# A change to a kernel

A Trainium2 kernel in raw Bass. Each change is traced through the code before it is run; then its result is given, and at the end why.

## The inputs

From the reference program:

~~~python
kernel_name = 'mk_decoder_postln_d2_seqx_r8_e5da28'
~~~

The reference program's inputs, by name, type and shape:

~~~text
x: float32 [4, 512, 128]
ctx_1024: float32 [4, 154, 128]
mask_BxS2_ik1: int32 [4, 154]
L0_attn_qkv_weight: float32 [384, 128]
L0_attn_qkv_weight_mask: float32 [384, 128]
L0_attn_out_weight: float32 [128, 128]
L0_attn_out_weight_mask: float32 [128, 128]
L0_attn_out_bias: float32 [128]
L0_attn_out_bias_mask: float32 [128]
L0_xattn_ln1_g: float32 [128]
L0_xattn_ln1_b: float32 [128]
L0_xattn_ln2_g: float32 [128]
L0_xattn_ln2_b: float32 [128]
L0_xattn_Wq: float32 [128, 1024]
L0_xattn_Wkv: float32 [128, 2048]
L0_xattn_Wo: float32 [1024, 128]
L0_ffn_router_w: float32 [16, 128]
L0_ffn_router_bias: float32 [16]
L0_ffn_up_proj: float32 [16, 128, 64]
L0_ffn_gate_proj: float32 [16, 128, 64]
L0_ffn_down_proj: float32 [16, 64, 128]
L0_ffn_sh_gate: float32 [128, 128]
L0_ffn_sh_up: float32 [128, 128]
L0_ffn_sh_down: float32 [128, 128]
L1_attn_Wq: float32 [128, 1024]
L1_attn_Wk: float32 [128, 1024]
L1_attn_Wv: float32 [128, 1024]
L1_attn_Wbeta: float32 [128, 16]
L1_attn_b_beta: float32 [16]
L1_attn_Wout: float32 [1024, 128]
L1_xattn_Wx: float32 [128, 128]
L1_xattn_bx: float32 [128]
L1_xattn_Wy: float32 [128, 128]
L1_xattn_by: float32 [128]
L1_xattn_Wv: float32 [128, 128]
L1_xattn_bv: float32 [128]
L1_ffn_Wr: float32 [8, 128]
L1_ffn_W1: float32 [8, 128, 512]
L1_ffn_b1: float32 [8, 512]
L1_ffn_Wo: float32 [512, 128]
L1_ffn_bo: float32 [128]
L1_ffn_gamma: float32 [128]
L1_ffn_beta: float32 [128]
~~~

## The kernel

This version passes the check below. Parts that the changes do not touch are left out, as marked.

~~~python
from contextlib import ExitStack
import numpy as np
import concourse.bass as bass
from concourse import mybir
F32 = mybir.dt.float32
F16 = mybir.dt.float16
I32 = mybir.dt.int32
U32 = mybir.dt.uint32
ALU = mybir.AluOpType
ACT = mybir.ActivationFunctionType
AX = mybir.AxisListType.X
NB, T, D, TC = 4, 512, 128, 154
NK = TC + T
SEL = 1024.0
NT = NB * T // 128
SB0 = 16512
ARENA0 = SB0 + 4 * 4992
MAGIC = 0x5F3759DF
SHARED = {
    "e_km": ("a_qk", 32), "e_kp": ("a_hi", 32), "e_vm": ("a_st", 32), "e_vp": ("a_vp", 4), "e_qm": ("a_v", 4),
    "e_q": ("a_mt", 128), "e_sm": ("a_mx", 128), "e_mx": ("a_mg", 16), "e_ng": ("a_mrow", 16), "e_mt": ("a_q2", 16),
    "e_row": ("a_sc", 128), "e_st": ("a_ex", 128), "e_ex": ("a_ot", 4), "e_pv": ("a_tt", 4), "e_add": ("a_gate", 2),
# ... lines 23 to 26 left out
def weave(*streams):
    live = [[g, n, 0] for g, n in streams]
    while live:
        s = min(live, key=lambda s: (s[2] + 1) / s[1])
        s[2] += 1
        if next(s[0], StopIteration) is StopIteration:
            live.remove(s)
def part(gen, n):
    for _ in range(n):
        if next(gen, StopIteration) is StopIteration:
            return
        yield
def later(n, gen):
    for _ in range(n):
        yield
    yield from gen
def run(gen):
    for _ in gen:
        pass
def bc(a, n):
    return a.unsqueeze(2).broadcast_to([a.shape[0], a.shape[1], n])
class Lane:
    def __init__(self, e, sem, name):
        self.e, self.sem, self.name, self.n, self.passed = e, sem, name, 0, {}
    def wait_ge(self, name, value):
        if value > 0 and self.passed.get(name, 0) < value:
            self.passed[name] = value
            self.e.wait_ge(self.sem(name), value + SHARED.get(name, ("", 0))[1])
    def step(self):
        self.n += 1
        return self.sem(self.name), 1
    def wait_own(self):
        self.wait_ge(self.name, self.n)
class Ring:
    until, bank = {}, {}
    def __init__(self, size, base=0):
        self.size, self.base, self.at = size, base, 0
    def take(self, t, key, n, name, value):
        if self.at + n > self.size:
            self.at = 0
        b = self.base + self.at
        self.at = (self.at + n) % self.size
        for i in range(b, b + n):
            if i in self.until:
                t.wait_ge(*self.until[i])
            self.until[i] = (name, value)
        self.bank[key] = b
        return b
class Room:
    def __init__(self, nc, word):
        self.nc, self.word = nc, word
    def take(self, name, words, dt=F32, parts=128):
        n = words * (2 if dt == F16 else 1)
        t = self.nc.alloc_sbuf_tensor_at(name, [parts, n], dt, offset=ARENA0 + 4 * self.word, align_bytes=4)
        self.word += words
        assert self.word <= 48128, (name, self.word)
        return t[:]
def build(nc, io, phases=6):
    with ExitStack() as ctx:
        sems = {}
        def sem(name):
            name = SHARED.get(name, (name, 0))[0]
            if name not in sems:
                sems[name] = ctx.enter_context(nc.semaphore(name))
            return sems[name]
        PS = ctx.enter_context(nc.psum_tensor("ps", [128, 8, 512], F32))
        def at(name, shape, dt, word):
            return nc.alloc_sbuf_tensor_at(name, shape, dt, offset=SB0 + 4 * word)
        X = at("X", [128, NT, 128], F32, 0)
        XT = at("XT", [128, NB * T], F32, 2048)
# ... lines 97 to 104 left out
        def xb(b):
            return X[:, 4 * b:4 * b + 4, :]
        def cols(b):
            return slice(T * b, T * b + T)
        def mm(e, out, lhsT, rhs, start=True, stop=True):
            return e.matmul(out, lhsT, rhs, start=start, stop=stop, skip_group_check=True)
        def copy(e, out, a):
            return e.activation(out, a, ACT.Copy)
        def stt(e, out, a, s, b, op0, op1):
            return e.scalar_tensor_tensor(out=out, in0=a, scalar=s, in1=b, op0=op0, op1=op1)
        def dma(e, name, out, in_):
            e.dma_start(out, in_).then_inc(sem(name), 16)
# ... lines 117 to 157 left out
        def transpose4(e, bk, src):
            for j in range(4):
                last = e.transpose(PS[:, bk, 128 * j:128 * j + 128], src[:, j, :], ident[:])
            return last
        def turn_tensor(t, s, b, banks=ring):
            bk = banks.take(t, ("turn", s, b), 1, "xt_" + s, b + 1)
            t.wait_ge("xr_" + s, b + 1)
            transpose4(t.e, bk, xb(b)).then_inc(sem("tp_" + s), 1)
        def turn_scalar(a, s, b):
            a.wait_ge("tp_" + s, b + 1)
            copy(a.e, XT[:, cols(b)], PS[:, bank["turn", s, b], :]).then_inc(sem("xt_" + s), 1)
        def add_vector(v, b, bk, done):
            v.e.tensor_tensor(xb(b), xb(b), PS[:, bk, :].rearrange("p (a b) -> p a b", a=4), ALU.add).then_inc(sem(done), 1)
# ... lines 171 to 186 left out
        ACC, AUX = 7, 6
        aux = Ring(1, 6)
        NG = 4 * NB
        def a_load_sync(s):
            e = s.e
            dma(e, "ld_wm", a_wm, io["qkv_m"])
            dma(e, "ld_wm", a_w, io["qkv_w"])
            dma(e, "ld_xt0", XT[:, cols(0)], io["x_T"][:, cols(0)])
            dma(e, "ld_cst", a_cst, io["a_cst"])
            dma(e, "ld_id", ident[:], io["ident"])
            dma(e, "ld_x", X[:], io["x_tm"])
            for b in range(1, NB):
                dma(e, f"ld_xt{b}", XT[:, cols(b)], io["x_T"][:, cols(b)])
            for o, i in ((a_wo, "ow"), (a_wom, "om"), (a_bo[0:1], "ob"), (a_bom[0:1], "obm")):
                dma(e, "ld_w0", o, io[i])
# ... lines 202 to 214 left out
        def a_load_out_vector(v):
            e = v.e
            gate = 1.5 * 2.0 ** -24
            v.wait_ge("ld_w0", 64)
            e.tensor_scalar(a_wom, a_wom, gate, None, ALU.is_gt)
            e.tensor_scalar(a_bom[0:1], a_bom[0:1], gate, None, ALU.is_gt).then_inc(*v.step())
            v.wait_own()
            e.tensor_tensor(a_wo, a_wo, a_wom, ALU.mult)
            e.tensor_tensor(a_bo[0:1], a_bo[0:1], a_bom[0:1], ALU.mult).then_inc(sem("a_gate"), 1)
        def a_clear_gpsimd(p):
            for i in range(2):
                p.wait_ge("a_vz", 2 * i)
                p.e.memset(a_VA[i], 0.0).then_inc(sem("a_vz"), 1)
                p.wait_ge("a_vz", 2 * i + 1)
                p.e.memset(a_VA[i][:, :, :, 8:9], 1.0).then_inc(sem("a_vz"), 1)
        def a_project_tensor(t, G, k):
            b, g = G // 4, G % 4
            t.wait_ge("a_gate", 1)
            t.wait_ge(f"ld_xt{b}", 16)
            bk = aux.take(t, ("aqk", G, k), 1, "a_st", 2 * G + k + 1)
            mm(t.e, PS[:, bk, :], a_w[:, 512 * k + 128 * g:512 * k + 128 * g + 128], XT[:, cols(b)]).then_inc(sem("a_qk"), 1)
        def a_project_scalar(a, G, k):
            a.wait_ge("ld_cst", 16)
            a.wait_ge("a_qk", 2 * G + k + 1)
            a.wait_ge("a_st", 2 * G + k - 1)
            if k == 0:
                last = copy(a.e, a_HI[k], PS[:, AUX, :])
            else:
                last = a.e.activation(a_HI[k], PS[:, AUX, :], ACT.Identity, bias=a_cst[:, 2:3])
            last.then_inc(sem("a_hi"), 1)
        def a_project_vector(v, G, k):
            out = (a_QS, a_KS)[k][G % 4]
            v.wait_ge("ld_cst", 16)
            v.wait_ge("a_hi", 2 * G + k + 1)
            v.wait_ge("a_sc", 8 * (G - 3))
            stt(v.e, out, a_HI[k], a_cst[:, k:k + 1], PS[:, AUX, :], ALU.mult, ALU.add).then_inc(sem("a_st"), 1)
        def a_values_tensor(t, b):
            bk = aux.take(t, ("av", b), 1, "a_v", b + 1)
            for c in range(4):
                last = mm(t.e, PS[:, bk, 128 * c:128 * c + 128], XT[:, T * b + 128 * c:T * b + 128 * c + 128], a_w[:, 1024:1152])
            last.then_inc(sem("a_vp"), 1)
        def a_values_scalar(a, b):
            a.wait_ge("a_vp", b + 1)
            a.wait_ge("a_vz", 2 * (b % 2) + 2)
            a.wait_ge("a_pv", 16 * (b - 1))
            copy(a.e, a_VA[b % 2][:, :, :, 0:8],
                 PS[:, AUX, :].rearrange("p (c h x) -> p c h x", c=4, h=16)).then_inc(sem("a_v"), 1)
        def a_max_tensor(t, G, s):
            hp, q, n = s // 4, s % 4, 8 * G + s
            bk = ring.take(t, ("amx", n), 2, "a_mx", n + 1)
            t.wait_ge("a_st", 2 * G + 2)
            for k in range(2):
                r = slice(32 * (2 * hp + k), 32 * (2 * hp + k) + 32)
                last = mm(t.e, PS[:, bk + k, :], a_QS[G % 4][r, 128 * q:128 * q + 128], a_KS[G % 4][r, :])
            last.then_inc(sem("a_mt"), 1)
        def a_max_vector(v, G, s):
            hp, q, n = s // 4, s % 4, 8 * G + s
            bk = bank["amx", n]
            v.wait_ge("a_mt", n + 1)
            v.wait_ge("a_mz", 1)
            v.wait_ge("a_mg", G - 1)
            out = a_MX[G % 2][:, q, :].rearrange("p (h r) -> p h r", h=4)[:, 2 * hp:2 * hp + 2, 0]
            v.e.tensor_reduce(out, PS[:, bk:bk + 2, :], AX, ALU.max).then_inc(sem("a_mx"), 1)
        def a_row_tensor(t, G):
            bk = aux.take(t, ("am", G), 1, "a_mrow", G + 1)
            t.wait_ge("id16", 1)
            t.wait_ge("a_mx", 8 * G + 8)
            for q in range(4):
                last = mm(t.e, PS[:, bk, 128 * q:128 * q + 128], a_MX[G % 2][:, q, :], ident16[:])
            last.then_inc(sem("a_mg"), 1)
        def a_row_scalar(a, G):
            a.wait_ge("a_mg", G + 1)
            a.wait_ge("a_q2", G - 1)
            copy(a.e, a_MR[G % 2], PS[:, AUX, :]).then_inc(sem("a_mrow"), 1)
        def a_row_gpsimd(p, G):
            p.wait_ge("a_vz", 4)
            p.wait_ge("a_mrow", G + 1)
            p.wait_ge("a_q2", G)
            p.e.tensor_tensor(a_QS[G % 4], a_QS[G % 4], a_MR[G % 2], ALU.add).then_inc(sem("a_q2"), 1)
        def a_score_tensor(t, G, s):
            c, hp, n = s // 2, s % 2, 8 * G + s
            bk = ring.take(t, ("as", n), 2, "a_ex", n + 1)
            t.wait_ge("a_q2", G + 1)
            for k in range(2):
                r = slice(32 * (2 * hp + k), 32 * (2 * hp + k) + 32)
                last = mm(t.e, PS[:, bk + k, :], a_KS[G % 4][r, 128 * c:128 * c + 128], a_QS[G % 4][r, :])
            last.then_inc(sem("a_sc"), 1)
        def a_score_scalar(a, G, s):
            c, hp, n = s // 2, s % 2, 8 * G + s
            bk = bank["as", n]
            a.wait_ge("a_sc", n + 1)
            a.wait_ge("a_pv", 4 * (G - 1) + c + 1)
            a.e.activation(a_E[c][:, 2 * hp:2 * hp + 2, :], PS[:, bk:bk + 2, :], ACT.Exp, scale=float(D) ** -0.5).then_inc(sem("a_ex"), 1)
        def a_pv_tensor(t, G, c):
            b, g = G // 4, G % 4
            t.wait_ge("a_ex", 8 * G + 2 * c + 2)
            t.wait_ge("a_v", b + 1)
            if c == 0:
                t.wait_ge("a_oc", G)
            for k in range(4):
                last = mm(t.e, PS[32 * k:32 * k + 32, ACC, :], a_VA[b % 2][:, c, 4 * g + k, :], a_E[c][:, k, :],
                          start=(c == 0), stop=(c == 3))
            last.then_inc(sem("a_pv"), 1)
        def a_take_scalar(a, G):
            a.wait_ge("a_pv", 4 * G + 4)
            a.wait_ge("a_sl", G - 1)
            copy(a.e, a_O[G % 2], PS[:, ACC, :]).then_inc(sem("a_oc"), 1)
        def a_den_tensor(t, G):
            bk = aux.take(t, ("ad", G), 1, "a_on", G + 1)
            t.wait_ge("a_oc", G + 1)
            transpose4(t.e, bk, a_O[G % 2].rearrange("p (q n) -> p q n", q=4)).then_inc(sem("a_sl"), 1)
        def a_den_vector(v, G):
            b, g = G // 4, G % 4
            ps = PS[:, AUX, :].rearrange("p (q h x) -> p q h x", q=4, h=4)
            rc = a_rec[:, 16 * (G % 2):16 * (G % 2) + 16].rearrange("p (q h) -> p q h", q=4)
            v.wait_ge("a_sl", G + 1)
            v.e.reciprocal(rc, ps[:, :, :, 8]).then_inc(*v.step())
            v.wait_own()
            v.wait_ge("a_tt", b - 1)
            out = a_oq[b % 2].rearrange("p q (h x) -> p q h x", x=8)[:, :, 4 * g:4 * g + 4, :]
            v.e.tensor_tensor(out, ps[:, :, :, 0:8], rc.unsqueeze(3).broadcast_to([128, 4, 4, 8]), ALU.mult).then_inc(sem("a_on"), 1)
        def a_out_tensor(t, b):
# ... lines 337 to 344 left out
            for j in range(4):
                o = PS[:, bk, 128 * j:128 * j + 128]
                mm(e, o, a_oT[b % 2][:, 128 * j:128 * j + 128], a_wo, stop=False)
                last = mm(e, o, ones[0:1, :], a_bo[0:1], start=False)
            last.then_inc(sem("a_out"), 1)
            for _ in range(3):
                yield
        def a_out_scalar(a, b):
            a.wait_ge("a_tt", b + 1)
            a.wait_ge("a_out", b - 1)
            copy(a.e, a_oT[b % 2], PS[:, AUX, :]).then_inc(sem("a_ot"), 1)
            for _ in range(4):
                yield
        def a_out_vector(v, b):
            yield
            v.wait_ge("a_out", b + 1)
            v.wait_ge("ld_x", 16)
            add_vector(v, b, AUX, "a_add")
            v.wait_ge("a_add", b + 1)
            yield from normalize(v, xb(b), 1e-5, "xr_A")
        def a_side_tensor(t):
            for b in range(NB - 1):
                yield from a_out_tensor(t, b)
                yield from later(2, ())
                turn_tensor(t, "A", b)
                yield from later(26 if b < NB - 2 else 1, ())
            for k in range(5):
                yield from b_keys_tensor(t, k)
        def a_side_scalar(a):
            for b in range(NB - 1):
                yield from a_out_scalar(a, b)
                yield from later(2, ())
                turn_scalar(a, "A", b)
                yield from later(26 if b < NB - 2 else 1, ())
        def a_side_vector(v):
            for b in range(NB - 1):
                yield from a_out_vector(v, b)
                yield from later(2, ())
                yield from later(26 if b < NB - 2 else 1, ())
            for k in range(5):
                yield from b_keys_vector(v, k)
        def a_tensor(t):
            t.wait_ge("ld_id", 16)
            for k in range(2):
                a_project_tensor(t, 0, k)
            side = a_side_tensor(t)
            for p in range(NG + 2):
                G = p - 2
                for s in range(8):
                    if p < NG:
                        a_max_tensor(t, p, s)
                    if G >= 0:
                        a_score_tensor(t, G, s)
                        if s % 2 and s > 1:
                            a_pv_tensor(t, G, s // 2 - 1)
                        if s == 1 and G:
                            a_pv_tensor(t, G - 1, 3)
                        if s == 5 and G:
                            a_den_tensor(t, G - 1)
                    if s in (0, 2) and p + 1 < NG:
                        a_project_tensor(t, p + 1, s // 2)
                    if s == 4 and 0 < p <= NG:
                        a_row_tensor(t, p - 1)
                    if s == 7 and p < NG and p % 4 == 0:
                        a_values_tensor(t, p // 4)
                    if 8 * p + s >= 62:
                        next(side, None)
            a_pv_tensor(t, NG - 1, 3)
            a_den_tensor(t, NG - 1)
            run(side)
        def a_scalar(a):
            for k in range(2):
                a_project_scalar(a, 0, k)
            side = a_side_scalar(a)
            for p in range(NG + 2):
                G = p - 2
                for s in range(8):
                    if G >= 0:
                        a_score_scalar(a, G, s)
                        if s == 2 and G:
                            a_take_scalar(a, G - 1)
                    if s in (0, 2) and p + 1 < NG:
                        a_project_scalar(a, p + 1, s // 2)
                    if s == 4 and 0 < p <= NG:
                        a_row_scalar(a, p - 1)
                    if s == 7 and p < NG and p % 4 == 0:
                        a_values_scalar(a, p // 4)
                    if 8 * p + s >= 62:
                        next(side, None)
            a_take_scalar(a, NG - 1)
            run(side)
        def a_vector(v):
            a_load_vector(v)
            for k in range(2):
                a_project_vector(v, 0, k)
            side = a_side_vector(v)
            for p in range(NG + 2):
                G = p - 2
                for s in range(8):
                    if p < NG:
                        a_max_vector(v, p, s)
                    if p == 1 and s == 7:
                        a_load_out_vector(v)
                    if s == 6 and G > 0:
                        a_den_vector(v, G - 1)
                    if s in (1, 3) and p + 1 < NG:
                        a_project_vector(v, p + 1, s // 2)
                    if 8 * p + s >= 62:
                        next(side, None)
            a_den_vector(v, NG - 1)
            run(side)
        def a_gpsimd(p):
            a_clear_gpsimd(p)
            for G in range(NG):
                a_row_gpsimd(p, G)
        def a_sync(s):
            a_load_sync(s)
            b_load_sync(s)
        A_TAIL = 13
        def a_tail_tensor(t):
            yield from a_out_tensor(t, NB - 1)
            for _ in range(4):
                yield
            turn_tensor(t, "A", NB - 1, ringP)
            yield from b_keys_tensor(t, 5, ringP)
        def a_tail_scalar(a):
            yield from a_out_scalar(a, NB - 1)
            for _ in range(4):
                yield
            turn_scalar(a, "A", NB - 1)
            yield from later(5, ())
        def a_tail_vector(v):
            yield from a_out_vector(v, NB - 1)
            for _ in range(4):
                yield
            yield from b_keys_vector(v, 5)
        NKP = NK + 6
        NU = 4 * NB
        r0 = Room(nc, 0)
        b_wq, b_wk, b_wv = (r0.take(n, 1024) for n in ("b_wq", "b_wk", "b_wv"))
        b_wo = r0.take("b_wo", 1024).rearrange("p (a n) -> p a n", a=8)
        b_ln = r0.take("b_ln", 4)
        b_sel = r0.take("b_sel", 512, F16).rearrange("p (a n) -> p a n", a=8)
        c_sel = r0.take("c_sel", 512, F16).rearrange("p (a n) -> p a n", a=8)
        b_KV = r0.take("b_KV", NB * NKP).rearrange("p (b n) -> p b n", b=NB)
        b_CX = r0.take("b_CX", 1024).rearrange("p (a n) -> p a n", a=8)
        b_LX = r0.take("b_LX", 512).rearrange("p (a n) -> p a n", a=4)
        rB = Room(nc, 9352)
        b_OT = [rB.take(f"b_OT{k}", 4096).rearrange("p (a n) -> p a n", a=8) for k in range(2)]
        b_E = [rB.take(f"b_E{k}", 1024).rearrange("p (c n) -> p c n", c=2) for k in range(6)]
        b_EL = [rB.take(f"b_EL{k}", 512) for k in range(2)]
        b_SUM = [rB.take(f"b_SUM{k}", 1024).rearrange("p (c n) -> p c n", c=2) for k in range(2)]
        b_V = [rB.take(f"b_V{k}", 1344).rearrange("p (c n) -> p c n", n=64) for k in range(3)]
        b_Hq = [rB.take(f"b_Hq{k}", 512, F16).rearrange("p (a n) -> p a n", a=2) for k in range(2)]
        b_Hk = [rB.take(f"b_Hk{k}", NKP, F16).rearrange("p (a n) -> p a n", a=2) for k in range(2)]
        b_Lq = rB.take("b_Lq", 512, F16).rearrange("p (a n) -> p a n", a=2)
        b_Lk = rB.take("b_Lk", NKP, F16).rearrange("p (a n) -> p a n", a=2)
        def b_four(name, words):
            return [rB.take(f"{name}{k}", words, F16).rearrange("p (t a n) -> p t a n", t=2, a=2) for k in range(2)]
        b_M1, b_M2, b_S1, b_S2 = b_four("b_M1", 1024), b_four("b_M2", 1024), b_four("b_S1", 2 * NKP), b_four("b_S2", 2 * NKP)
        b_den = [rB.take(f"b_den{k}", 512) for k in range(2)]
        b_rd = rB.take("b_rd", 512)
        b_rp = rB.take("b_rp", 512, F16).rearrange("p (k n) -> p k n", k=2)
        b_one = rB.take("b_one", 128).rearrange("p (g n) -> p g n", g=4)
        b_mx = rB.take("b_mx", 32).rearrange("p (c q h) -> p c q h", c=2, q=4)
        b_mm = rB.take("b_mm", 8, F16).rearrange("p (q h) -> p q h", q=4)
        b_mrow = rB.take("b_mrow", 256, F16)
        ringS, ringM, ringP = Ring(2, 0), Ring(2, 2), Ring(2, 4)
        def b_load_sync(s):
            for o, i in ((b_wq, "x_wq"), (b_wk, "x_wk"), (b_wv, "x_wv"), (b_wo, "x_wo"), (b_ln, "x_ln"),
                         (b_CX, "ctx_tm"), (b_sel, "b_sel"), (c_sel[0:48], "c_sel")):
                dma(s.e, "ld_w1", o, io[i])
        B_KEYS = (("l", 0), ("l", 1), ("c", 0), ("c", 1), ("l", 2), ("l", 3))
        B_KEYS_OF = (4, 4, 5, 6)
        def b_keys_tensor(t, k, banks=ring):
            kind, i = B_KEYS[k]
            for _ in range(5):
                yield
            bk = banks.take(t, ("bkv", k), 1, "b_kv", k + 1)
            t.wait_ge("b_ln", k + 1)
            transpose4(t.e, bk, b_LX if kind == "l" else b_CX[:, 4 * i:4 * i + 4, :]).then_inc(sem("b_kt"), 1)
        def b_keys_vector(v, k):
            e = v.e
            kind, i = B_KEYS[k]
            v.wait_ge("ld_w1", 128)
            if kind == "l":
                v.wait_ge("xr_A", i + 1)
                v.wait_ge("b_kt", k)
                yield from normalize(v, xb(i), 1e-5, "b_ln", b_LX)
            else:
                yield from normalize(v, b_CX[:, 4 * i:4 * i + 4, :], 1e-5, "b_ln")
            for _ in range(2):
                yield
            bk = bank["bkv", k]
            v.wait_ge("b_kt", k + 1)
            if kind == "l":
                e.tensor_scalar(b_KV[:, i, TC:NK], PS[:, bk, :], b_ln[:, 2:3], b_ln[:, 3:4], ALU.mult, ALU.add).then_inc(sem("b_kv"), 1)
            else:
                for j in range(2):
                    last = e.tensor_scalar(b_KV[:, 2 * i + j, 0:TC], PS[:, bk, 256 * j:256 * j + TC], b_ln[:, 0:1], b_ln[:, 1:2],
                                           ALU.mult, ALU.add)
                last.then_inc(sem("b_kv"), 1)
        def b_clear_vector(v):
            e = v.e
            v.wait_ge("a_pv", 64)
            v.wait_ge("a_sl", 16)
            for x in b_Hk + [b_Lk]:
                e.memset(x[:, :, NK:NKP], 0.0)
            e.memset(b_KV[:, :, NK:NKP], 0.0)
            e.memset(b_one, 1.0 / SEL).then_inc(*v.step())
            v.wait_own()
            e.memset(b_one[:, :, 0:4], 0.0).then_inc(*v.step())
            v.wait_own()
            for g in range(4):
                e.memset(b_one[:, g, g:g + 1], 1.0 / SEL)
            for i in range(2):
                e.memset(b_S2[i][64:128], 0.0)
            e.memset(b_M2[0][64:128], 0.0)
            e.memset(b_M2[1][64:128], 0.0).then_inc(*v.step())
            v.wait_own()
            e.memset(b_S2[0][64:65], -1.0)
            e.memset(b_S2[1][64:65], -1.0).then_inc(sem("b_z"), 1)
        def b_project_tensor(t, u, k):
            e, b, g = t.e, u // 4, u % 4
            n = 9 * u + k + 1
            bk = ringP.take(t, ("bp", u, k), 1, *(("b_lo", 6 * u + k + 1) if k < 6 else ("b_pc", n)))
            t.wait_ge("b_kv", B_KEYS_OF[b])
            t.wait_ge("b_z", 1)
            if k < 2:
                c = 256 * g + 128 * k
                last = mm(e, PS[:, bk, :], b_wq[:, c:c + 128], b_KV[:, b, TC:NK])
            elif k < 6:
                c, h = 256 * g + 128 * ((k - 2) // 2), 333 * (k % 2)
                last = mm(e, PS[:, bk, 0:333], b_wk[:, c:c + 128], b_KV[:, b, h:h + 333])
            else:
                w = b_wv[:, 256 * g:256 * g + 256]
                for c in range(2 * (k - 6), min(2 * (k - 6) + 2, 5)):
                    last = mm(e, PS[:, bk, 256 * (c % 2):256 * (c % 2) + 256], b_KV[:, b, 128 * c:128 * c + 128], w)
                if k == 8:
                    for j in range(4):
                        last = mm(e, PS[32 * j:32 * j + 32, bk, 256:320], b_KV[:, b, 640:NKP], w[:, 64 * j:64 * j + 64])
            last.then_inc(sem("b_pm"), 1)
        def b_project_scalar(a, u, k):
            e, i, n = a.e, u % 2, 9 * u + k + 1
            bk = bank["bp", u, k]
            a.wait_ge("b_pm", n)
            if k < 6:
                a.wait_ge(f"b_w{i}", 64 * (u // 2))
                a.wait_ge("b_mt", 16 * (u - 1))
                if k < 2:
                    last = copy(e, b_Hq[i][:, k, :], PS[:, bk, :])
                else:
                    h = 333 * (k % 2)
                    last = copy(e, b_Hk[i][:, (k - 2) // 2, h:h + 333], PS[:, bk, 0:333])
            else:
                a.wait_ge("b_pv", 11 * (u - 2))
                c = 8 * (k - 6)
                w = 512 if k < 8 else 320
                last = copy(e, b_V[u % 3][:, c:c + w // 64, :], PS[:, bk, 0:w].rearrange("p (c n) -> p c n", n=64))
            last.then_inc(sem("b_pc"), 1)
        def b_project_vector(v, u, k):
            e, i = v.e, u % 2
            bk = bank["bp", u, k]
            v.wait_ge("b_pc", 9 * u + k + 1)
            v.wait_ge(f"b_w{(u - 1) % 2}", 64 * ((u + 1) // 2))
            if k < 2:
                last = e.tensor_tensor(b_Lq[:, k, :], PS[:, bk, :], b_Hq[i][:, k, :], ALU.subtract)
            else:
                a, h = (k - 2) // 2, 333 * (k % 2)
                last = e.tensor_tensor(b_Lk[:, a, h:h + 333], PS[:, bk, 0:333], b_Hk[i][:, a, h:h + 333], ALU.subtract)
            last.then_inc(sem("b_lo"), 1)
        def b_scratch_sync(s, u):
            e, i = s.e, u % 2
            w = f"b_w{i}"
            s.wait_ge("b_r", 96 * (u - 1))
            s.wait_ge("b_pc", 9 * u + 2)
            dma(e, w, io["s_xq"][i, 0], b_Hq[i])
            s.wait_ge("b_lo", 6 * u + 2)
            dma(e, w, io["s_xq"][i, 1], b_Lq)
            s.wait_ge("b_pc", 9 * u + 6)
            dma(e, w, io["s_xk"][i, 0], b_Hk[i])
            s.wait_ge("b_lo", 6 * u + 6)
            dma(e, w, io["s_xk"][i, 1], b_Lk)
        def b_stack_sync(s, u):
            e, i = s.e, u % 2
            xq = io["s_xq"][i].rearrange("s (t p) a n -> s p t a n", t=2)
            xk = io["s_xk"][i].rearrange("s (t p) a n -> s p t a n", t=2)
            s.wait_ge(f"b_w{i}", 64 * (u // 2 + 1))
            s.wait_ge("b_sc", 11 * (u - 1))
            s.wait_ge("b_z", 1)
            dma(e, "b_r", b_M1[i][0:64], xq[0])
            dma(e, "b_r", b_S1[i][0:64], xk[0])
            dma(e, "b_r", b_M1[i][64:128], xq[0])
            dma(e, "b_r", b_M2[i][0:64], xq[1])
            dma(e, "b_r", b_S1[i][64:128], xk[1])
            dma(e, "b_r", b_S2[i][0:64], xk[0])
        def b_max_tensor(t, u, n):
            a, q, h = n // 8, n // 2 % 4, 333 * (n % 2)
            bk = ringM.take(t, ("bm", u, n), 2, "b_mx", 16 * u + n + 1)
            t.wait_ge("b_pc", 9 * u + 6)
            for par in range(2):
                r = slice(64 * par, 64 * par + 64)
                last = mm(t.e, PS[:, bk + par, 0:333], b_Hq[u % 2][r, a, 128 * q:128 * q + 128], b_Hk[u % 2][r, a, h:h + 333])
            last.then_inc(sem("b_mt"), 1)
        def b_max_vector(v, u, n):
            a, q, bk = n // 8, n // 2 % 4, bank["bm", u, n]
            v.wait_ge("b_mt", 16 * u + n + 1)
            out = b_mx[:, n % 2, q, :].rearrange("p (t a) -> p t a", a=2)[:, :, a]
            v.e.tensor_reduce(out, PS[:, bk:bk + 2, 0:333], AX, ALU.max).then_inc(sem("b_mx"), 1)
        def b_row_vector(v, u):
            v.wait_ge("b_mx", 16 * u + 16)
            v.wait_ge("b_mg", u)
            v.e.tensor_tensor(b_mm, b_mx[:, 0], b_mx[:, 1], ALU.max).then_inc(sem("b_mm"), 1)
        def b_row_tensor(t, u):
            bk = ringP.take(t, ("br", u), 1, "b_mrow", u + 1)
            t.wait_ge("b_mm", u + 1)
            for q in range(4):
                last = mm(t.e, PS[0:4, bk, 128 * q:128 * q + 128], b_mm[:, q, :], ident16[:])
            last.then_inc(sem("b_mg"), 1)
        def b_row_scalar(a, u):
            a.wait_ge("b_mg", u + 1)
            a.wait_ge("b_mw", 16 * u)
            copy(a.e, b_mrow[0:4], PS[0:4, bank["br", u], :]).then_inc(sem("b_mrow"), 1)
        def b_row_sync(s, u):
            s.wait_ge("b_mrow", u + 1)
            s.wait_ge("b_mr", 16 * u)
            dma(s.e, "b_mw", io["s_xm"], b_mrow[0:4])
            s.wait_ge("b_mw", 16 * (u + 1))
            dma(s.e, "b_mr", b_M2[u % 2][64:65].rearrange("p t a n -> p (t a) n"), io["s_xm"].unsqueeze(0))
        def b_score_tensor(t, u, s):
            e, i, n = t.e, u % 2, 11 * u + s
            bk = ringS.take(t, ("bs", n), 2, "b_ex", n + 1)
            t.wait_ge("b_mr", 16 * (u + 1))
            t.wait_ge("b_r", 96 * (u + 1))
            if s < 10:
                c, a = 128 * (s // 2), s % 2
                for par in range(2):
                    mm(e, PS[:, bk + par, :], b_S1[i][:, par, a, c:c + 128], b_M1[i][:, par, a, :], stop=False)
                    last = mm(e, PS[:, bk + par, :], b_S2[i][:, par, a, c:c + 128], b_M2[i][:, par, a, :], start=False)
            else:
                for S, M, first in ((b_S1[i], b_M1[i], True), (b_S2[i], b_M2[i], False)):
                    for j in range(4):
                        last = mm(e, PS[32 * j:32 * j + 32, bk, :], S[:, j % 2, j // 2, 640:NKP], M[:, j % 2, j // 2, :],
                                  start=first, stop=not first)
            last.then_inc(sem("b_sc"), 1)
        def b_score_scalar(a, u, s):
            n = 11 * u + s
            bk = bank["bs", n]
            a.wait_ge("b_sc", n + 1)
            if s < 10:
                k = 10 * u + s
                o, w = (k - 6) // 10, (k - 6) % 10
                a.wait_ge("b_pv", 11 * o + w + 1)
                a.wait_ge("b_sum", 8 * o + (w - 2 if w > 1 else w) + 1)
                a.e.activation(b_E[k % 6], PS[:, bk:bk + 2, :], ACT.Exp, scale=0.125).then_inc(sem("b_ex"), 1)
            else:
                a.wait_ge("b_dm", u - 1)
                a.e.activation(b_EL[u % 2], PS[:, bk, :], ACT.Exp, scale=0.125).then_inc(sem("b_ex"), 1)
        def b_sum_gpsimd(p, u):
            for s in range(2, 10):
                a, k = s % 2, 10 * u + s
                p.wait_ge("b_ex", 11 * u + s + 1)
                p.wait_ge("b_sum", 8 * u + s - 2)
                p.wait_ge("b_dm", u)
                x = b_E[(k - 2) % 6] if s < 4 else b_SUM[a]
                p.e.tensor_tensor(b_SUM[a], x, b_E[k % 6], ALU.add).then_inc(sem("b_sum"), 1)
        def b_pv_tensor(t, u, s):
            e, V = t.e, b_V[u % 3]
            t.wait_ge("b_ex", 11 * u + s + 1)
            t.wait_ge("b_pc", 9 * u + 9)
            if u == 0:
                t.wait_ge("a_add", 4)
                t.wait_ge("a_oc", 16)
            if s < 10:
                c, a = s // 2, s % 2
                if c == 0:
                    t.wait_ge("b_oc", 2 * u - 1 + a)
                for par in range(2):
                    last = mm(e, PS[64 * par:64 * par + 64, 6 + a, :], V[:, 4 * c + 2 * a + par, :], b_E[(10 * u + s) % 6][:, par, :],
                              start=(c == 0), stop=False)
            else:
                for j in range(4):
                    par, r = j % 2, slice(32 * j, 32 * j + 26)
                    last = mm(e, PS[64 * par:64 * par + 64, 6 + j // 2, :], V[r, 20, :], b_EL[u % 2][r, :], start=False)
            last.then_inc(sem("b_pv"), 1)
        def b_take_scalar(a, u, k):
            b, g = u // 4, u % 4
            a.wait_ge("b_pv", 11 * u + 11)
            a.wait_ge("a_out", 4)
            a.wait_ge("b_out", b - 1)
            copy(a.e, b_OT[b % 2][:, 2 * g + k, :], PS[:, 6 + k, :]).then_inc(sem("b_oc"), 1)
        def b_den_tensor(t, u):
            e, g = t.e, u % 4
            bk = ringP.take(t, ("bd", u), 1, "b_dn", u + 1)
            t.wait_ge("b_sum", 8 * u + 8)
            for j in range(4):
                mm(e, PS[32 * j:32 * j + 32, bk, :], b_one[:, g, :], b_SUM[j // 2][:, j % 2, :], stop=False)
            for j in range(4):
                r = slice(32 * j, 32 * j + 26)
                last = mm(e, PS[32 * j:32 * j + 32, bk, :], b_one[r, g, :], b_EL[u % 2][r, :], start=False)
            last.then_inc(sem("b_dm"), 1)
        def b_den_vector(v, u):
            b, bk = u // 4, bank["bd", u]
            v.wait_ge("b_dm", u + 1)
            v.wait_ge("b_dn", u)
            if u % 4 == 0:
                last = v.e.tensor_copy(b_den[b % 2], PS[:, bk, :])
            else:
                last = v.e.tensor_tensor(b_den[b % 2], b_den[b % 2], PS[:, bk, :], ALU.add)
            last.then_inc(sem("b_dn"), 1)
        def b_out_tensor(t, b, banks=ringP):
# ... lines 756 to 758 left out
            for a in range(8):
                bk = banks.take(t, ("bsel", b, a), 1, "b_sel", 8 * b + a + 1)
                t.wait_ge("b_rt", b + 1)
                mm(e, PS[:, bk, :], b_sel[:, a, :], b_rp[:, 0, :], stop=False)
                mm(e, PS[:, bk, :], b_sel[:, a, :], b_rp[:, 1, :], start=False).then_inc(sem("b_st"), 1)
                yield
            yield
# ... lines 766 to 774 left out
        def b_out_vector(v, b):
            e, O = v.e, b_OT[b % 2]
            v.wait_ge("b_dn", 4 * b + 4)
            e.reciprocal(b_rd, b_den[b % 2]).then_inc(*v.step())
            yield
            v.wait_own()
            e.tensor_copy(b_rp[:, 0, :], b_rd).then_inc(*v.step())
            v.wait_own()
            e.tensor_tensor(b_rp[:, 1, :], b_rd, b_rp[:, 0, :], ALU.subtract).then_inc(sem("b_rt"), 1)
            for _ in range(3):
                yield
# ... lines 786 to 797 left out
        B_OUT = 16
        def b_side_tensor(t):
            yield from a_tail_tensor(t)
            yield from later(66 - A_TAIL + 5, ())
            for b in range(NB - 1):
                yield from b_out_tensor(t, b)
                yield from later(3, ())
                turn_tensor(t, "B", b, ringP)
                yield from later(44 - B_OUT - 3, ())
        def b_side_scalar(a):
            yield from a_tail_scalar(a)
            yield from later(66 - A_TAIL + 5, ())
            for b in range(NB - 1):
                yield from later(B_OUT + 3, ())
                turn_scalar(a, "B", b)
                yield from later(44 - B_OUT - 3, ())
        def b_side_vector(v):
            yield from a_tail_vector(v)
            yield from later(66 - A_TAIL + 5, ())
            for b in range(NB - 1):
                yield from b_out_vector(v, b)
                yield from later(44 - B_OUT, ())
        B_ITEM = {0: 0, 1: 1, 2: 2, 3: 3, 5: 4, 6: 5, 7: 6, 8: 7, 9: 8}
# ... lines 821 to 873 left out
        def b_gpsimd(p):
            for u in range(NU):
                b_sum_gpsimd(p, u)
        def b_sync(s):
            for u in range(-2, NU):
                if 0 <= u + 1 < NU:
                    b_stack_sync(s, u + 1)
                if u + 2 < NU:
                    b_scratch_sync(s, u + 2)
                if 0 <= u + 1 < NU:
                    b_row_sync(s, u + 1)
                if u == 13:
                    c_load_sync(s)
        def b_tail_tensor(t):
            yield from b_out_tensor(t, NB - 1, ring)
            for _ in range(6):
                yield
            turn_tensor(t, "B", NB - 1)
        def b_tail_scalar(a):
            yield from later(B_OUT + 6, ())
            turn_scalar(a, "B", NB - 1)
        def b_tail_vector(v):
            yield from b_out_vector(v, NB - 1)
# ... lines 897 to 910 left out
        def c_load_sync(s):
            s.wait_ge("b_pm", 9 * NU)
            for o, i in ((c_rw, "m_rw"), (c_rb[0:1], "m_rb"), (iota, "iota16"), (c_up, "m_up"), (c_gt, "m_gate"),
                         (c_sg, "m_sg"), (c_su, "m_su")):
                dma(s.e, "ld_w2", o, io[i])
        def c_load_down_sync(s):
            s.wait_ge("b_pv", 11 * NU)
            s.wait_ge("b_dm", NU)
            s.wait_ge("b_mr", 16 * NU)
            dma(s.e, "ld_w2b", c_dn, io["m_down"])
        def pick(v, lg, bits, idx, idxf):
            e = v.e
            for j in range(4):
                last = e.max(bits[:, j, :], lg[:, j, :])
            last.then_inc(*v.step())
            v.wait_own()
            for j in range(4):
                last = e.max_index(idx[:, j, :], bits[:, j, :], lg[:, j, :])
            last.then_inc(*v.step())
            v.wait_own()
            e.tensor_copy(idxf, idx[:, :, 0:2]).then_inc(*v.step())
        def c_start_vector(v):
            v.wait_ge("b_pv", 11 * NU)
            v.wait_ge("b_dm", NU)
            v.wait_ge("b_oc", 2 * NU)
            v.e.memset(c_CT[0], 0.0)
            v.e.memset(c_CT[1], 0.0).then_inc(*v.step())
            v.wait_own()
            v.wait_ge("ld_w2", 112)
        def c_route_tensor(t, b):
# ... lines 941 to 944 left out
            for j in range(4):
                o = PS[:, bk, 16 * j:16 * j + 16]
                mm(e, o, XT[:, T * b + 128 * j:T * b + 128 * j + 128], c_rw, stop=False)
                last = mm(e, o, ones[0:1, :], c_rb[0:1], start=False)
            last.then_inc(sem("c_lt"), 1)
            yield
# ... lines 951 to 955 left out
        def c_route_scalar(a, b):
            a.wait_ge("c_df", b + 1)
            a.e.activation(c_wt[:, 1, :], c_wt[:, 0, :], ACT.Exp).then_inc(sem("c_ew"), 1)
            yield
# ... lines 960 to 990 left out
        def c_experts(b, p, route, rest, turned):
            if b and 1 < p < 6:
                next(rest, None)
            if p in (2, 6):
                next(route, None)
            if b and p == 7:
                turned()
# ... lines 998 to 1016 left out
        def c_experts_scalar(a, b):
            route = c_route_scalar(a, b + 1) if b + 1 < NB else iter(())
            for p in range(9):
                c_experts(b, p, route, iter(()), lambda: turn_scalar(a, "C", b - 1))
                n = 9 * b + p
                a.wait_ge("c_gm", n + 1)
                a.wait_ge("c_h", n - 2)
                a.e.activation(c_SG[n % 3], PS[:, bank["cgu", b, p], :], ACT.Silu).then_inc(sem("c_sl"), 1)
                yield
# ... lines 1026 to 1046 left out
        def c_down_tensor(t, b):
            e, H = t.e, c_H[b % 2]
            bo = ring.take(t, ("cd", b), 1, "c_add", b + 1)
            t.wait_ge("c_h", 9 * b + 9)
            t.wait_ge("ld_w2b", 16)
            for j in range(4):
                for p in range(9):
                    last = mm(e, PS[:, bo, 128 * j:128 * j + 128], H[:, p, 128 * j:128 * j + 128], c_dn[:, p, :],
                              start=(p == 0), stop=(p == 8))
            last.then_inc(sem("c_dm"), 1)
        def c_down_vector(v, b):
            v.wait_ge("c_dm", b + 1)
            v.wait_ge("xr_B", b + 1)
            v.wait_ge("xt_B", b + 1)
            add_vector(v, b, bank["cd", b], "c_add")
            v.wait_ge("c_add", b + 1)
            yield from normalize(v, xb(b), 1e-5, "xr_C")
        def c_order(lane, route, experts, tail, keys0, keys1, down):
            weave((route(lane, 0), 1))
            weave((tail, 23), (experts(lane, 0), 9))
            yield
            weave((experts(lane, 1), 9))
            weave((experts(lane, 2), 9), (keys0, 27))
            weave((experts(lane, 3), 9), (part(keys1, 11), 11))
            down(lane, 3)
            weave((part(keys1, 1), 1))
# ... lines 1073 to 1095 left out
        def d_load_sync(s):
            s.wait_ge("b_out", 4)
            for o, i in ((d_wq, "d_wq"), (d_wk, "d_wk"), (d_wv, "d_wv"), (d_wo, "d_wo"), (d_wb, "d_wb"),
                         (d_bb[0:1], "d_bb"), (d_ml, "mask_l"), (d_mu, "mask_u")):
                dma(s.e, "ld_w3", o, io[i])
        def d_clear_gpsimd(p):
            p.wait_ge("b_out", 4)
            p.wait_ge("b_sum", 8 * NU)
            p.e.memset(d_KB, 0.0).then_inc(sem("d_zp"), 1)
        def d_clear_vector(v):
            e = v.e
            v.wait_ge("c_dm", 4)
            for x in d_XE + d_S:
                e.memset(x, 0.0)
            e.memset(d_BD, 0.0).then_inc(sem("d_zv"), 1)
        def d_keys_tensor(t, b):
# ... lines 1112 to 1115 left out
            for c in range(4):
                o = PS[:, bk, 16 * c:16 * c + 16]
                mm(e, o, XT[:, T * b + 128 * c:T * b + 128 * c + 128], d_wb, stop=False)
                last = mm(e, o, ones[0:1, :], d_bb[0:1], start=False)
            last.then_inc(sem("d_btm"), 1)
            for c in range(4):
# ... lines 1122 to 1145 left out
        def d_turned_tensor(t, b, p):
            n = 8 * b + p
            bk = ring.take(t, ("dkt", n), 1, "d_kb", n + 1)
            for c in range(4):
                last = t.e.transpose(PS[:, bk, 128 * c:128 * c + 128], d_Kn[b % 2][:, c, 128 * p:128 * p + 128], ident[:])
            last.then_inc(sem("d_ktp"), 1)
        def d_turned_scalar(a, b, p):
            n, bk = 8 * b + p, bank["dkt", 8 * b + p]
            a.wait_ge("d_ktp", n + 1)
            copy(a.e, d_KT[b % 2][:, p, :], PS[:, bk, :])
            a.wait_ge("d_gm", n)
            a.wait_ge("d_zp", 1)
            for par in range(2):
                r = slice(64 * par, 64 * par + 64)
                last = copy(a.e, d_KB[r, par, :], PS[r, bk, :])
            last.then_inc(sem("d_kb"), 1)
# ... lines 1162 to 1185 left out
        def d_keys_vector(v, b):
# ... lines 1187 to 1211 left out
            G = d_GA.rearrange("p (h c n) -> p h c n", h=16, c=4)
# ... lines 1213 to 1227 left out
        def d_keys_gpsimd(p, b):
# ... lines 1229 to 1238 left out
            XL = d_XI.rearrange("p (l s t) -> p l s t", l=2, s=32)
# ... lines 1240 to 1274 left out
        def d_prep_sync(s, u):
            b, g, j = u // 4, u % 4, u % 2
            sx = io["s_x"][b % 2].rearrange("(q v u) (l s t) -> q v l s u t", q=4, v=2, l=2, s=32)
            XEu = d_XE[j].rearrange("p h c n -> p (h c) n")
            s.wait_ge("d_xw", 16 * (b + 1))
            s.wait_ge("d_out", u - 1)
            s.wait_ge("d_zv", 1)
            for q in range(4):
                dma(s.e, f"d_xe{j}", XEu[32 * q:32 * q + 32, :, 32 * q:32 * q + 32], sx[q, g % 2, g // 2])
            yield
        def d_fold_tensor(t, u, h):
            j, n = u % 2, 4 * u + h
            bk = ring.take(t, ("dln", n), 1, "d_ln", n + 1)
            t.wait_ge("d_pp", 8 * u + 4 + 4 * (h // 2))
            t.wait_ge(f"d_xe{j}", 64 * (u // 2 + 1))
            for c in range(4):
                last = mm(t.e, PS[:, bk, 128 * c:128 * c + 128], d_LN[j][:, h, c, :], d_XE[j][:, h, c, :])
            last.then_inc(sem("d_lt"), 1)
        def d_fold_scalar(a, u, h):
            n = 4 * u + h
            a.wait_ge("d_lt", n + 1)
            copy(a.e, d_LN[u % 2][:, h], PS[:, bank["dln", n], :].rearrange("p (c n) -> p c n", c=4)).then_inc(sem("d_ln"), 1)
# ... lines 1297 to 1376 left out
        def d_chain_tensor(t, u):
# ... lines 1378 to 1380 left out
            for c in range(4):
# ... lines 1382 to 1412 left out
                for a in range(2):
                    if c:
                        mm(e, PS[:, bo, 128 * a:128 * a + 128], d_S[j][:, a, :], d_QT[j][:, a, 128 * c:128 * c + 128], stop=False)
                    for par in range(2):
                        h = 2 * a + par
# ... lines 1418 to 1428 left out
        def d_chain_scalar(a, u):
            for c in range(4):
                m = 4 * u + c
                for _ in range(5):
                    yield
                a.wait_ge("d_om", m + 1)
                a.wait_ge("d_out", u)
                copy(a.e, d_OT[:, :, 128 * c:128 * c + 128],
                     PS[:, bank["do", m], 0:256].rearrange("p (a n) -> p a n", a=2)).then_inc(sem("d_ot"), 1)
                yield
# ... lines 1439 to 1477 left out
        def d_add_vector(v, u):
            b, g = u // 4, u % 4
            v.wait_ge("d_out", u + 1)
            if g == 0:
                v.wait_ge("xr_C", b + 1)
                v.wait_ge("xt_C", b + 1)
            else:
                v.wait_ge("d_add", u)
            add_vector(v, b, bank["dout", u], "d_add")
        def d_late_tensor(t, b):
            yield
            turn_tensor(t, "D", b)
        def d_late_scalar(a, b):
            yield
            turn_scalar(a, "D", b)
# ... lines 1493 to 1533 left out
        E_SIZE = [128, 26]
        def e_load_sync(s):
            s.wait_ge("d_out", 12)
            for o, i in ((e_wx, "y_wx"), (e_wy, "y_wy"), (e_wv, "y_wv"), (e_cT, "ctx_T"), (e_bxy, "y_bxy"), (e_bv[0:1], "y_bv"),
                         (e_mc, "mask_c"), (e_mr[0:1], "mask_r"), (f_w1, "f_w1"), (f_b1[0:8], "f_b1"), (f_wo, "f_wo"),
                         (f_rw, "f_rw"), (f_bo[0:1], "f_bo"), (f_gb[0:1], "f_gb"), (f_iota, "iota16"), (f_sel[0:8], "sel8")):
                dma(s.e, "ld_w4", o, io[i])
        def e_first_tensor(t):
# ... lines 1542 to 1546 left out
            for b in range(NB):
                yield
                bk = ring.take(t, ("ev", b), 1, "e_vp", b + 1)
                for c in range(2):
                    n = E_SIZE[c]
                    o = PS[0:n, bk, 128 * c:128 * c + 128]
                    mm(e, o, e_cT[:, TC * b + 128 * c:TC * b + 128 * c + n], e_wv, stop=False)
                    last = mm(e, o, ones[0:1, 0:n], e_bv[0:1], start=False)
                last.then_inc(sem("e_vm"), 1)
        def e_first_vector(v):
# ... lines 1557 to 1573 left out
        def e_first_scalar(a):
            a.wait_ge("d_xw", 64)
            for b in range(NB):
                yield
        def e_attend_tensor(t, b):
# ... lines 1579 to 1587 left out
            for j in range(4):
                o = PS[:, bk + j // 2, TC * (j % 2):TC * (j % 2) + TC]
                mm(e, o, e_Qp[i][:, 128 * j:128 * j + 128], e_Kp[:, kb], stop=False)
                last = mm(e, o, ones[0:1, :], e_mrf[0:1, kb], start=False)
            last.then_inc(sem("e_sm"), 1)
            yield
# ... lines 1594 to 1601 left out
            for c in range(2):
                n = E_SIZE[c]
                mm(e, PS[0:n, bk + c, :], e_Kp[:, TC * b + 128 * c:TC * b + 128 * c + n], e_Qp[i], stop=False)
                last = mm(e, PS[0:n, bk + c, :], ones[0:1, 0:n], e_row[i][0:1], start=False)
            last.then_inc(sem("e_st"), 1)
            yield
# ... lines 1608 to 1666 left out
        def e_stream(lane, first, attend):
            yield from first(lane)
            for b in range(3):
                yield from attend(lane, b)
# ... lines 1671 to 1682 left out
        def f_start_tensor(t):
            bk = ring.take(t, "fgam", 1, "f_gam", 1)
            mm(t.e, PS[:, bk, 0:256], ones[0:1, :], f_gb[0:1]).then_inc(sem("f_gm"), 1)
        def f_start_vector(v):
            v.wait_ge("d_out", 16)
            v.wait_ge("f_gm", 1)
            v.e.tensor_copy(f_gam, PS[:, bank["fgam"], 0:256]).then_inc(sem("f_gam"), 1)
# ... lines 1690 to 1731 left out
        def f_hidden_tensor(t, b):
            e, i = t.e, b % 2
            t.wait_ge("f_xm", 8 * b + 8)
            for a in range(4):
                n, bk, c = 4 * b + a, 6 + a % 2, slice(128 * a, 128 * a + 128)
                t.wait_ge("f_h", n - 1)
                for k in range(8):
                    if k % 2 == 0:
                        yield
                    mm(e, PS[:, bk, :], f_w1[:, k, c], f_XM[i][:, k, :], start=(k == 0), stop=False)
                mm(e, PS[:, bk, :], f_b1[0:8, c], f_MT[i][0:8], start=False).then_inc(sem("f_hm"), 1)
            yield
            yield
            bk = ring.take(t, ("fo", b), 1, "f_y", b + 1)
            t.wait_ge("f_h", 4 * b + 4)
            for j in range(4):
                o = PS[:, bk, 128 * j:128 * j + 128]
                for a in range(4):
                    mm(e, o, f_HT[i][:, a, 128 * j:128 * j + 128], f_wo[:, a, :], start=(a == 0), stop=False)
                last = mm(e, o, ones[0:1, :], f_bo[0:1], start=False)
            last.then_inc(sem("f_om"), 1)
        def f_hidden_scalar(a, b):
            a.wait_ge("d_out", 16)
            a.wait_ge("f_om", b - 1)
            for k in range(4):
                n = 4 * b + k
                for _ in range(4):
                    yield
                a.wait_ge("f_hm", n + 1)
                a.e.activation(f_HT[b % 2][:, k, :], PS[:, 6 + k % 2, :], ACT.Gelu).then_inc(sem("f_h"), 1)
# ... lines 1762 to 1782 left out
        def f_late_tensor(t, b):
            for _ in range(5):
                yield
            turn_tensor(t, "D", b)
            yield
            yield from e_attend_tensor(t, b)
        def f_late_scalar(a, b):
            for _ in range(5):
                yield
            turn_scalar(a, "D", b)
            yield
            yield from e_attend_scalar(a, b)
        def f_late_vector(v, b):
            yield from normalize(v, xb(b), 1e-5, "xr_D", k=7)
            for _ in range(3):
                yield
            yield from e_attend_vector(v, b)
        def f_order(lane, route, hidden, late):
            weave((route(lane, 0), 6))
            for b in range(NB):
                streams = [(hidden(lane, b), 19)]
                if b + 1 < NB:
                    streams.append((later(8, route(lane, b + 1)), 16))
                if b == 0:
                    streams.append((late(lane, NB - 1), 16))
                weave(*streams)
        def store_sync(s, stage):
            for b in range(NB):
                s.wait_ge("xr_" + stage, b + 1)
                dma(s.e, "store", io["out"][:, 4 * b:4 * b + 4, :], xb(b))
            s.wait_ge("store", 16 * NB)
        def none(lane, *_):
            return iter(())
# ... lines 1816 to 1865 left out
        def _(e):
            p = Lane(e, sem, "pool")
            a_gpsimd(p)
            b_gpsimd(p)
            if phases == 2:
                return
            d_clear_gpsimd(p)
            for b in range(NB):
                d_keys_gpsimd(p, b)
# ... lines 1875 to 1888 left out
OUTS = ["out"]
SCRATCH = {"s_g": ([128, 2048], F32), "s_x": ([2, 128, 2048], F32), "s_xq": ([2, 2, 128, 2, 512], F16), "s_xk": ([2, 2, 128, 2, NK + 6], F16), "s_xm": ([4, 512], F16)}
PHASES = 6
def kernel(**inputs):
# ... lines 1893 to 1896 left out
    def stacked(w):
        out = np.zeros((D, 2, 16, 32), np.float32)
        out[:, :, :, 1:25] = np.tile(w[:, :2 * D].reshape(D, 2, 16, 8), (1, 1, 1, 3))
        return np.concatenate([out.reshape(D, 1024), w[:, 2 * D:]], 1)
# ... lines 1901 to 1935 left out
    def experts(w):
        return w.transpose(1, 0, 2).reshape(D, -1)
# ... lines 1938 to 1941 left out
    arrays |= {
# ... lines 1943 to 1949 left out
        "iota16": np.tile(np.arange(16, dtype=np.float32), (128, 1)),
# ... lines 1951 to 1958 left out
        "eye32": np.tile(np.eye(32, dtype=np.float32).reshape(1, 1024), (128, 1)),
# ... lines 1960 to 1975 left out
    arrays = {k: np.ascontiguousarray(v) for k, v in arrays.items()}
    nc = bacc.Bacc("TRN2", target_bir_lowering=False, num_devices=1)
    io = {k: nc.dram_tensor(k, v.shape, mybir.dt.from_np(v.dtype), kind="ExternalInput").ap()
          for k, v in arrays.items()}
    io["out"] = nc.dram_tensor("out", [128, NT, 128], F32, kind="ExternalOutput").ap()
    for k, (shape, dt) in SCRATCH.items():
        io[k] = nc.dram_tensor(k, shape, dt).ap()
# ... lines 1983 to 1987 left out
~~~

## The check

Each version is built for the chip and then run in the instruction-level simulator with its race detector on. The run must end, and the outputs must be finite and agree with the reference within bounds. A version can fail by a data race, a semaphore race, a deadlock, NaN or inf, wrong values, a read of memory that it has not written, or a refusal by the build. The simulator fills memory that was never written with NaN and refuses most reads of bytes that still belong to an earlier tile. The race detector takes semaphore waits and drains, with what follows from them, as order. Queue order serves between TensorE's matmuls and transposes, except in the row-tile case below; on another engine it does not order a compute instruction's write after an earlier compute instruction's read, whatever the distance. It also counts as data races, when nothing orders them, two engines on one PSUM bank and 32-partition quadrant, reads included; two matmuls from different row tiles of one tiling mode into one bank and quadrant; and two Pool instructions in which different Q7 cores both read or both write the same 16 partitions, the cores being counted from each operand's start partition. A wait on an engine's compute instruction covers its earlier compute instructions. Most reads of SBUF or PSUM bytes last written under another tensor's name are refused, padding included.

## Change 1, to the kernel above

~~~diff
--- before.py
+++ after.py
@@ -551,6 +551,7 @@
             for x in b_Hk + [b_Lk]:
                 e.memset(x[:, :, NK:NKP], 0.0)
             e.memset(b_KV[:, :, NK:NKP], 0.0)
+            e.transpose(b_rd[:, 0:512], b_den[0])
             e.memset(b_one, 1.0 / SEL).then_inc(*v.step())
             v.wait_own()
             e.memset(b_one[:, :, 0:4], 0.0).then_inc(*v.step())
~~~

### Trace

1. The diff has one hunk, in `b_clear_vector`. It adds `e.transpose(b_rd[:, 0:512], b_den[0])` on VectorE, after the memset of `b_KV[:, :, NK:NKP]` and before `e.memset(b_one, 1.0 / SEL).then_inc(*v.step())`. It reads SBUF `b_den[0]` and writes SBUF `b_rd`. No PSUM bank and no semaphore count changes.

2. Are shapes and engine legal? `b_den = [rB.take(f"b_den{k}", 512) for k in range(2)]` and `b_rd = rB.take("b_rd", 512)` are both F32, 128 partitions by 512 words, so `b_rd[:, 0:512]` is the whole buffer. The Trainium skill, in "VectorE: DVE Perf Modes", gives VectorE a transpose of 32x32 blocks from SBUF to SBUF. 128 and 512 are both multiples of 32, and both operands start at partition 0. Nothing printed shows a refusal. The skill's timing is for bf16; it does not say that a 4-byte element is barred.

3. Where do the bytes lie? `rB` starts at word 9352. `b_OT` takes 8192, to 17544; `b_E` 6144, to 23688; `b_EL` 1024, to 24712; `b_SUM` 2048, to 26760; `b_V` 4032, to 30792. `b_Hq` takes 1024, to 31816. NKP is 154 + 512 + 6 = 672, so `b_Hk` takes 1344, to 33160; `b_Lq` and `b_Lk` end at 34344. `b_M1` and `b_M2` take 2048 each, to 38440; `b_S1` and `b_S2` take 2688 each, to 43816. So `b_den[0]` is words 43816 to 44328, `b_den[1]` ends at 44840, and `b_rd` is 44840 to 45352. None of the buffers cleared in `b_clear_vector` overlaps `b_den[0]`.

4. Who writes `b_den[0]` before this read? The only printed writers are in `b_den_vector`: `v.e.tensor_copy(b_den[b % 2], PS[:, bk, :])` for `u % 4 == 0`, and the add for other u. The first trip, u = 0, has b = 0 and writes `b_den[0]` after `v.wait_ge("b_dm", u + 1)`, that is b_dm at 1.

5. Could that u = 0 copy precede the clear? b_dm reaches 1 in `b_den_tensor(t, 0)`, which needs `b_sum` at 8 and matmuls over `b_one`. `b_sum` needs `b_ex`, which needs `b_sc`, which needs `b_r` at 96. The DMAs for it sit behind `s.wait_ge("b_z", 1)` in `b_stack_sync`. `b_project_tensor` also has `t.wait_ge("b_z", 1)`. `b_z` is raised only by the last line of `b_clear_vector`. So the first write of `b_den[0]` always follows the clear, whatever order the partly unseen `b_vector` has. A middle trip, u = 5, writes `b_den[1]`; u = 15 likewise. None helps the early read.

6. Could the bytes hold something valid from phase A? The phase A allocations are left out, so whether an `a_` buffer covered words 43816 to 44328 is not visible. If one did, the bytes were last written under another tensor's name, and the check refuses that read. If none did, the bytes were never written. Both cases are an illegal read under the name `b_den0`.

7. Could a race be met sooner? The function begins with `v.wait_ge("a_pv", 64)` and `v.wait_ge("a_sl", 16)`, covering the attention matmuls and the transposes of `a_O`. Buffers still live in the late output projection, such as `a_oT`, would have to lie under `b_den` or `b_rd` for a race; their addresses are unseen. The later first write by `b_den_vector` carries no `a_out` wait either, while `b_take_scalar` into `b_OT` does, which suggests the late buffers lie lower. No race is shown.

8. Do later accesses follow the new instruction safely? The next memset steps the lane and `v.wait_own()` follows, which covers the transpose. The later `tensor_copy` into `b_den[0]` and `e.reciprocal(b_rd, b_den[b % 2])` therefore come in order. That reciprocal overwrites all 512 words of `b_rd` before `b_rp` reads it, so the transposed values never reach an output. Wrong values and NaN in the output are closed; a NaN fill could still be seen on the way in `b_rd`.

9. Semaphore counts: the transpose adds no `then_inc`, so `v.n` and every wait stay as before, and no deadlock arises.

10. Weighing: the read of `b_den[0]` ahead of its first writer is certain on every schedule, because `b_z` gates that writer. A NaN report or an unseen-address race ranks behind it. The forecast is a refused read of memory that was never written or still belongs to another tensor, at the added transpose.

Verdict before the run: it reads memory that it has not written, or goes out of bounds (chance of passing: 3 in 100).

### Result

The version read memory that it had not written, or went out of bounds.

~~~text
RuntimeError: Attempt to read data for sbuf tensor b_den0_129 (id: 86) accessed memory that's uninitialized
~~~

## Trying a fix

Steps 4 to 6 found this: the message's `b_den0` is `b_den[0]`, read by the added transpose before any write. A repair must put that read behind `b_dn` at 4, in `b_out_vector`; a memset in the clear could hit unseen phase A buffers.

~~~diff
--- before.py
+++ after.py
@@ -552,5 +552,4 @@
                 e.memset(x[:, :, NK:NKP], 0.0)
             e.memset(b_KV[:, :, NK:NKP], 0.0)
-            e.transpose(b_rd[:, 0:512], b_den[0])
             e.memset(b_one, 1.0 / SEL).then_inc(*v.step())
             v.wait_own()
@@ -777,4 +776,7 @@
             e, O = v.e, b_OT[b % 2]
             v.wait_ge("b_dn", 4 * b + 4)
+            if b == 0:
+                e.transpose(b_rd[:, 0:512], b_den[0]).then_inc(*v.step())
+                v.wait_own()
             e.reciprocal(b_rd, b_den[b % 2]).then_inc(*v.step())
             yield
~~~

With `b_dn` at 4, the copy and three adds have filled all of `b_den[0]`. The new step and `v.wait_own()` order the transpose before the reciprocal, which overwrites `b_rd`, and before the copy at u = 8. The lane count rises by one on both signal and wait, so no deadlock follows. No space is added. The remaining risk is a left-out line that counts the lane's steps, or the transpose's handling of 4-byte elements. Chance of passing: 93 in 100.

The patched version passed the check.

The run confirms that the transpose, 4-byte elements included, runs cleanly once `b_den[0]` is filled; the patched version was not run on a chip. The patch cures the read but gives up its place in `b_clear_vector`. The cause's "must put that read behind `b_dn` at 4" is too strong: at 1 the `tensor_copy` has written all 512 words. Its memset objection guesses at left-out allocations.

## Why change 1 failed

The deciding rule, that unwritten memory may as a rule not be read, comes from the check. Before the change, `e.reciprocal(b_rd, b_den[b % 2])` kept it through `v.wait_ge("b_dn", 4 * b + 4)`; no printed line of `b_clear_vector` read `b_den`. A chip would read stale bytes into `b_rd`, and the reciprocal would overwrite them before `b_rp` reads `b_rd`, so no printed line carries them to the output. Whether a phase A buffer still in use lies under `b_rd` is not printed. Not run on a chip.

The trace in hindsight. The forecast was right. Steps 4 and 5 decided it and hold.

Step 6 left open, on left-out phase A allocations, whether the bytes were never written or belonged to another tensor; the message says uninitialized. Step 7 guessed from unseen addresses that the late buffers "lie lower". The runs do not settle that: the failing run stopped at the read, and the patched version has no write of `b_rd` in the clear. Step 2 left the transpose's 4-byte legality open; the build accepted it, and the patched version ran with it.

To carry over. When an instruction is added to a setup routine, find the first writer of each buffer it reads and check that this write is ordered before the read. A writer that waits on a semaphore which only the same routine raises, at its end, cannot be. Under this check, a result that is overwritten later does not excuse an unwritten source.
